# A change to a kernel

A Trainium2 kernel in Tile. Each change is traced through the code before it is run; then its result is given, and at the end why.

## The inputs

From the reference program:

~~~python
kernel_name = 'mk_seq_preln_d1_jaxref_r4_f6ece6'
~~~

The reference program's inputs, by name, type and shape:

~~~text
L0_attn_x: float32 [2, 2048, 256]
L0_attn_W1q: float32 [256, 256]
L0_attn_b1q: float32 [256]
L0_attn_W2q: float32 [256, 256]
L0_attn_b2q: float32 [256]
L0_attn_W1k: float32 [256, 256]
L0_attn_b1k: float32 [256]
L0_attn_W2k: float32 [256, 256]
L0_attn_b2k: float32 [256]
L0_attn_W1v: float32 [256, 256]
L0_attn_b1v: float32 [256]
L0_attn_W2v: float32 [256, 256]
L0_attn_b2v: float32 [256]
L0_attn_ln_w: float32 [256]
L0_attn_ln_b: float32 [256]
L0_ffn_tile_sigs: float32 [8, 32]
L0_ffn_W: float32 [8, 256, 256]
L0_ffn_b: float32 [8, 256]
~~~

## The kernel

This version passes the check below.

~~~python
from contextlib import ExitStack
import numpy as np
import concourse.bass as bass
import concourse.tile as tile
from concourse import mybir
from concourse.bass import ds
from concourse._compat import with_exitstack
F32 = mybir.dt.float32
FR = mybir.dt.float32r
I32 = mybir.dt.int32
BF = mybir.dt.bfloat16
AF = mybir.ActivationFunctionType
ALU = mybir.AluOpType
AX = mybir.AxisListType
PSUM = bass.MemoryType.PSUM
DRAM = bass.MemoryType.DRAM
P = 128
B, T, D = 2, 2048, 256
NT = T // P
NE = 8
NPOS = 32
GT = 4
GW = GT * P
NG = B * T // GW
GB = NG // B
FAHEAD, FSTART = 4, 6
EPS = 1e-5
SCALE = 1.0 / float(np.sqrt(np.float32(256 * 512)))
RW = 516
OOB = 1 << 20
SEGMENTS = [
    [(0, t) for t in range(NT)] + [(1, t) for t in range(NT // 2)],
    [(1, t) for t in range(NT // 2, NT)],
]
NBLK = [len(s) + NE - 1 for s in SEGMENTS]
C_ID, C_MASK, C_TRI, C_ONE, C_IE, C_MT, C_BI, C_PI, C_DG = 0, 128, 256, 384, 512, 520, 552, 592, 599
C_W = C_DG + 4
@with_exitstack
def tile_kernel(ctx: ExitStack, tc: tile.TileContext, x, wmlp, bcol, brow, sigT, peT, wffn, bffn, cst, rowid, out):
    nc = tc.nc
    pool = ctx.enter_context(tc.tile_pool(name="pool", bufs=1))
    ps = ctx.enter_context(tc.tile_pool(name="ps", bufs=5, space=PSUM))
    pso = ctx.enter_context(tc.tile_pool(name="pso", bufs=2, space=PSUM))
    pss = ctx.enter_context(tc.tile_pool(name="pss", bufs=1, space=PSUM))
    dram = ctx.enter_context(tc.tile_pool(name="dram", bufs=1, space=DRAM))
    ncnt = [0]
    def t_(shape, dt, tag, bufs=1, pl=None):
        ncnt[0] += 1
        return (pl or pool).tile(shape, dt, tag=tag, name=f"{tag}_{ncnt[0]}", bufs=bufs)
    def mm_ps():
        return t_([P, 512], F32, "mm", 5, ps)
    def split(hi_eng, lo_eng, src, hi, lo):
        if hi_eng is nc.scalar:
            nc.scalar.copy(hi, src)
        else:
            hi_eng.tensor_copy(hi, src)
        lo_eng.tensor_tensor(lo, src, hi, op=ALU.subtract)
    half = t_([P, 1], F32, "half")
    nc.gpsimd.memset(half, -0.5)
    warm = t_([P, 1], F32, "warm")
    nc.scalar.activation(warm, half, AF.Gelu)
    cs = t_([P, C_W], F32, "cs")
    ident = cs[:, C_ID : C_ID + P]
    maskT = cs[:, C_MASK : C_MASK + P]
    bc = t_([P, 10], F32, "bc")
    rows_bc = t_([P, 3, D], F32, "rbc")
    bvc, lnw, lnb = rows_bc[:, 0, :], rows_bc[:, 1, :], rows_bc[:, 2, :]
    now = [0]
    due = {}
    def later(n, f, *a):
        due.setdefault(now[0] + n, []).append((f, a))
    def slot(f, *a):
        for g_, b_ in due.pop(now[0], []):
            g_(*b_)
        f(*a)
        now[0] += 1
    def idle():
        pass
    wst, wh, wl = {}, {}, {}
    def load_w(m, eng):
        wst[m] = t_([P, 2, D], F32, "y", 4)
        eng.dma_start(wst[m], wmlp[m].rearrange("(k p) n -> p k n", p=P))
    def split_w(m):
        wh[m] = t_([P, 2, D], FR, f"wh{m}")
        wl[m] = t_([P, 2, D], FR, f"wl{m}")
        split(nc.scalar, nc.vector, wst[m], wh[m], wl[m])
    def rstd_of(mv, n):
        r = t_([P, n], F32, f"rstd{n}", 4)
        v = t_([P, n], F32, f"veps{n}", 4)
        nc.vector.tensor_scalar_add(v, mv[:, :, 1], EPS)
        nc.gpsimd.tensor_tensor(r, v, half.to_broadcast([P, n]), op=ALU.pow)
        return r
    def stats(src, mv):
        st = t_([P, 6], F32, "bst", 3)
        nc.vector.bn_stats(st, src)
        nc.vector.bn_aggr(mv, st)
    def mm6(po, lh, ll, rh, rl):
        seq = [(lh[0], rh[0]), (lh[1], rh[1]), (ll[0], rh[0]), (ll[1], rh[1]), (lh[0], rl[0]), (lh[1], rl[1])]
        for i, (a, b_) in enumerate(seq):
            nc.tensor.matmul(po, a, b_, start=i == 0, stop=i == 5)
    G = [dict() for _ in range(NG)]
    def load_x(g, per_chunk=False):
        xt = t_([P, GT, D], F32, "x", 2)
        src = x[g * GW : (g + 1) * GW, :].rearrange("(c p) d -> p c d", p=P)
        if per_chunk:
            for c in range(0, GT, 2):
                nc.sync.dma_start(xt[:, c : c + 2, :], src[:, c : c + 2, :])
        else:
            nc.sync.dma_start(xt, src)
        G[g]["x"] = xt
        G[g]["mv"] = t_([P, GT, 2], F32, "mv1", 2)
        G[g]["r"] = [None] * GT
        G[g]["xn"] = [None] * GT
        G[g]["xb"] = [None] * GT
    def ln1_stats(g, c, own=False):
        d = G[g]
        stats(d["x"][:, c, :], d["mv"][:, c, :])
        if own:
            d["r"][c] = rstd_of(d["mv"][:, c : c + 1, :], 1)[:, 0:1]
    def ln1_rstd(g):
        r4 = rstd_of(G[g]["mv"], GT)
        G[g]["r"] = [r4[:, c : c + 1] for c in range(GT)]
    def ln1_norm(g, c):
        d = G[g]
        d["xn"][c] = t_([P, D], F32, "xn", 4)
        nc.vector.tensor_scalar(
            d["xn"][c], d["x"][:, c, :], d["mv"][:, c, 0:1], d["r"][c], op0=ALU.subtract, op1=ALU.mult
        )
    def xb_of(g, c):
        d = G[g]
        d["xb"][c] = t_([P, D], F32, "xb", 6)
        nc.gpsimd.tensor_tensor(d["xb"][c], d["x"][:, c, :], lnb, op=ALU.add)
    def u_X(g, chunks=range(GT)):
        d = G[g]
        if "pT" not in d:
            d["pT"] = [mm_ps() for _ in range(2)]
        for c in chunks:
            for k in range(2):
                nc.tensor.transpose(d["pT"][k][:, c * P : (c + 1) * P], d["xn"][c][:, k * P : (k + 1) * P], ident)
        if chunks[-1] == GT - 1:
            d["xh"], d["xl"] = [], []
            for k in range(2):
                h = t_([P, GW], FR, "xh", 2)
                l = t_([P, GW], FR, "xl", 2)
                nc.scalar.copy(h, d["pT"][k])
                d["xh"].append(h)
                d["xl"].append(l)
            later(1, X_lo, g)
    def X_lo(g):
        d = G[g]
        for k in range(2):
            nc.vector.tensor_tensor(d["xl"][k], d["pT"][k], d["xh"][k], op=ALU.subtract)
    def u_L1(g, m, o):
        d = G[g]
        pm = mm_ps()
        osl = slice(o * P, (o + 1) * P)
        mm6(pm, [wh[m][:, k, osl] for k in range(2)], [wl[m][:, k, osl] for k in range(2)], d["xh"], d["xl"])
        h = t_([P, GW], FR, "hh", 4)
        l = t_([P, GW], FR, "hl", 4)
        h32 = t_([P, GW], F32, "f32", 4)
        b1 = bc[:, 2 * m + o : 2 * m + o + 1]
        nc.scalar.activation(h, pm, AF.Gelu, bias=b1)
        nc.scalar.activation(h32, pm, AF.Gelu, bias=b1)
        d.setdefault(("hh", m), []).append(h)
        d.setdefault(("hl", m), []).append(l)
        later(1, lambda: nc.vector.tensor_tensor(l, h32, h, op=ALU.subtract))
    def u_L2(g, m, o):
        d = G[g]
        pm = mm_ps()
        osl = slice(o * P, (o + 1) * P)
        mm6(
            pm,
            [wh[m][:, k, osl] for k in range(2)],
            [wl[m][:, k, osl] for k in range(2)],
            d[("hh", m - 3)],
            d[("hl", m - 3)],
        )
        r = t_([P, GW], F32, "q32" if m == 3 else "k32", 4 if m == 3 else 2)
        nc.scalar.activation(r, pm, AF.Identity, bias=bc[:, 2 * m + o : 2 * m + o + 1])
        d.setdefault("q" if m == 3 else "k", []).append(r)
    def u_KT(g, cp):
        d = G[g]
        pm = mm_ps()
        for j in range(2):
            c = cp * 2 + j
            for k in range(2):
                nc.tensor.transpose(pm[:, j * D + k * P : j * D + (k + 1) * P], d["k"][k][:, c * P : (c + 1) * P], ident)
        t32 = t_([P, 2, D], F32, "kt", 4)
        nc.scalar.copy(t32, pm.rearrange("p (j d) -> p j d", j=2))
        d.setdefault("kt", []).extend([t32[:, 0, :], t32[:, 1, :]])
    def u_SC(g):
        d = G[g]
        pm = mm_ps()
        for c in range(GT):
            csl = slice(c * P, (c + 1) * P)
            for k in range(2):
                nc.tensor.matmul(pm[:, csl], d["k"][k][:, csl], d["q"][k][:, csl], start=k == 0, stop=k == 1)
        s32 = t_([P, GT, P], F32, "s32", 2)
        d["s"] = s32
        later(
            1,
            lambda: nc.vector.tensor_tensor(
                s32, pm.rearrange("p (c i) -> p c i", c=GT), maskT.unsqueeze(1).to_broadcast([P, GT, P]), op=ALU.mult
            ),
        )
    def u_V(g, cp):
        d = G[g]
        pm = mm_ps()
        for j in range(2):
            csl = slice((cp * 2 + j) * P, (cp * 2 + j + 1) * P)
            mm6(
                pm[:, j * D : (j + 1) * D],
                [d[("hh", 2)][k][:, csl] for k in range(2)],
                [d[("hl", 2)][k][:, csl] for k in range(2)],
                [wh[5][:, k, :] for k in range(2)],
                [wl[5][:, k, :] for k in range(2)],
            )
        t32 = t_([P, 2, D], F32, "v32", 4)
        d.setdefault("v", []).extend([t32[:, 0, :], t32[:, 1, :]])
        later(
            1,
            lambda: nc.vector.scalar_tensor_tensor(
                t32,
                pm.rearrange("p (j d) -> p j d", j=2),
                SCALE,
                bvc.unsqueeze(1).to_broadcast([P, 2, D]),
                op0=ALU.mult,
                op1=ALU.add,
            ),
        )
    state = {}
    def u_PV(g, c):
        d = G[g]
        t = (g % GB) * GT + c
        po = t_([P, D], F32, "po", 2, pso)
        csl = slice(c * P, (c + 1) * P)
        nc.tensor.matmul(po, d["s"][:, c, :], d["v"][c], start=True, stop=t == 0)
        if t > 0:
            for k in range(2):
                nc.tensor.matmul(po, d["q"][k][:, csl], state["S"][:, k, :], start=False, stop=k == 1)
        p = dict(po=po, t=t, b=g // GB, g=g, c=c)
        post_0(p)
        later(1, post_1, p)
        later(2, post_2, p)
        later(3, post_3, p)
    def u_ST(g, c):
        d = G[g]
        t = (g % GB) * GT + c
        if t == NT - 1:
            return
        if t == 0:
            state["ps"] = t_([P, 2, D], F32, "st", 1, pss)
        for k in range(2):
            nc.tensor.matmul(
                state["ps"][:, k, :],
                d["kt"][c][:, k * P : (k + 1) * P],
                d["v"][c],
                start=t == 0 and k == 0,
                stop=True,
                skip_group_check=True,
            )
        state["S"] = t_([P, 2, D], F32, "S", 2)
        nc.scalar.copy(state["S"], state["ps"])
    def post_0(p):
        t = p["t"]
        br = p["br"] = t_([P, D], F32, "br", 3)
        if p["b"] == 0:
            nc.gpsimd.indirect_dma_start(
                out=br,
                out_offset=None,
                in_=bffn,
                in_offset=bass.IndirectOffsetOnAxis(ap=R["ix"][:, t : t + 1], axis=0),
                bounds_check=NE - 1,
                oob_is_err=False,
            )
            nc.sync.dma_start(bstage[t * P : (t + 1) * P, :], br)
        else:
            nc.sync.dma_start(br, bstage[t * P : (t + 1) * P, :])
    def post_1(p):
        mv = t_([P, 1, 2], F32, "mvo", 3)
        stats(p["po"], mv[:, 0, :])
        p["r"] = rstd_of(mv, 1)
        p["u"] = t_([P, D], F32, "u", 2)
        nc.vector.scalar_tensor_tensor(p["u"], p["po"], mv[:, 0, 0:1], lnw, op0=ALU.subtract, op1=ALU.mult)
    def post_2(p):
        x1 = p["x1"] = t_([P, D], F32, "x1", 2)
        nc.vector.scalar_tensor_tensor(x1, p["u"], p["r"][:, 0:1], G[p["g"]]["xb"][p["c"]], op0=ALU.mult, op1=ALU.add)
        mv = p["mv"] = t_([P, 1, 2], F32, "mvp", 3)
        stats(x1, mv[:, 0, :])
        p["r2"] = rstd_of(mv, 1)
        rw = p["rw"] = t_([P, RW], F32, "rw", 3)
        gt = p["b"] * NT + p["t"]
        nc.vector.tensor_copy(rw[:, 2 * D : RW].bitcast(I32), R["rid"][:, gt : gt + 1].to_broadcast([P, RW - 2 * D]))
        nc.gpsimd.tensor_tensor(rw[:, 0:D], x1, p["br"], op=ALU.add)
    def post_3(p):
        rw = p["rw"]
        nc.vector.tensor_scalar(
            rw[:, D : 2 * D], p["x1"], p["mv"][:, 0, 0:1], p["r2"][:, 0:1], op0=ALU.subtract, op1=ALU.mult
        )
        seg, pos = where[(p["b"], p["t"])]
        scatter_row(seg, rw, R["slot"][seg][:, pos : pos + 1])
    def scatter_row(seg, row, sl):
        ii = nc.gpsimd.indirect_dma_start(
            out=srt[seg],
            out_offset=bass.IndirectOffsetOnAxis(ap=sl, axis=0),
            in_=row,
            in_offset=None,
            bounds_check=NBLK[seg] * P - 1,
            oob_is_err=False,
        )
        tc.declare_no_dep(ii.ins, group=f"srt{seg}", reason="every row is written once")
        tc.add_to_no_dep_group(f"srt{seg}", ii.ins)
    where = {}
    for s, sg in enumerate(SEGMENTS):
        for i, bt in enumerate(sg):
            where[bt] = (s, i)
    R = dict(rid=t_([P, B * NT], I32, "rid"), slot=[], pad=[], be=[])
    srt = [dram.tile([NBLK[s] * P, RW], F32, tag=f"srt{s}", name=f"srt{s}") for s in range(len(SEGMENTS))]
    bstage = dram.tile([T, D], F32, tag="bstage", name="bstage")
    zt = t_([P, RW], F32, "zt")
    sg = t_([P, NE], F32, "sg")
    pe_t = t_([P, GW], F32, "pe_t")
    def route_loads():
        nc.scalar.dma_start(sg, sigT)
        nc.scalar.dma_start(pe_t, peT)
        nc.gpsimd.memset(zt[:, : 2 * D], 0.0)
        nc.gpsimd.memset(zt[:, 2 * D : RW].bitcast(I32), OOB)
    def u_route():
        s1 = t_([P, NE], F32, "s1")
        s2 = t_([P, NE], F32, "s2")
        s4 = t_([P, 4, NE], F32, "s4")
        nc.vector.tensor_scalar(s1, sg, 0.0, None, op0=ALU.is_gt)
        nc.vector.tensor_scalar(s2, sg, 0.0, None, op0=ALU.is_lt)
        nc.vector.tensor_tensor(s1, s1, s2, op=ALU.subtract)
        nc.vector.tensor_tensor(
            s4,
            s1.unsqueeze(1).to_broadcast([P, 4, NE]),
            cs[:, C_DG : C_DG + 4].unsqueeze(2).to_broadcast([P, 4, NE]),
            op=ALU.mult,
        )
        pm = mm_ps()
        for i in range(4):
            nc.tensor.matmul(
                pm[:, i * 4 * NE : (i + 1) * 4 * NE],
                pe_t[:, i * P : (i + 1) * P],
                s4.rearrange("p q e -> p (q e)"),
                start=True,
                stop=True,
            )
        R["pm"] = pm
    def route_idx():
        sc = t_([P, NT, NE], F32, "sc")
        nc.vector.tensor_copy(
            sc.rearrange("p (q i) e -> p q i e", i=4),
            R["pm"][:, : NT * NE].rearrange("p (i q e) -> p q i e", q=4, e=NE),
        )
        yield
        mx = t_([P, NT], F32, "mx")
        nc.vector.tensor_reduce(mx, sc, axis=AX.X, op=ALU.max)
        yield
        eq = t_([P, NT, NE], F32, "eq")
        nc.vector.tensor_tensor(eq, sc, mx.unsqueeze(2).to_broadcast([P, NT, NE]), op=ALU.is_ge)
        yield
        ie = cs[:, C_IE : C_IE + NE]
        nc.vector.tensor_tensor(eq, eq, ie.unsqueeze(1).to_broadcast([P, NT, NE]), op=ALU.mult)
        yield
        mi = t_([P, NT], F32, "mi")
        nc.vector.tensor_reduce(mi, eq, axis=AX.X, op=ALU.min)
        yield
        oh = t_([P, NT, NE], F32, "oh")
        nc.vector.tensor_tensor(
            oh, mi.unsqueeze(2).to_broadcast([P, NT, NE]), ie.unsqueeze(1).to_broadcast([P, NT, NE]), op=ALU.is_equal
        )
        R["oh"] = oh
        yield
        ix = t_([P, NT], F32, "ix")
        nc.vector.tensor_scalar_add(ix, mi, float(NE))
        ixi = t_([P, NT], I32, "ixi")
        nc.vector.tensor_copy(ixi, ix)
        R["ix"] = ixi
    def u_rank():
        oh = R["oh"]
        W_ = NT * NE
        pm = mm_ps()
        ohf = oh.rearrange("p t e -> p (t e)")
        nc.tensor.matmul(pm[:, 0:W_], cs[:, C_TRI : C_TRI + P], ohf, start=True, stop=True)
        nc.tensor.matmul(pm[:, W_ : 2 * W_], cs[:, C_ONE : C_ONE + P], ohf, start=True, stop=True)
        R["rp"] = pm
    def route_rank():
        rk = t_([P, 2, NT, NE], F32, "rk")
        nc.vector.tensor_copy(rk, R["rp"][:, : 2 * NT * NE].rearrange("p (a t e) -> p a t e", a=2, e=NE))
        R["rk"] = rk
    def route_seg(s):
        sgm, oh, rk = SEGMENTS[s], R["oh"], R["rk"]
        n = len(sgm)
        nb = NBLK[s]
        pa = t_([P, n, NE], F32, "r_pa")
        pb = t_([P, n, NE], F32, "r_pb")
        rks = t_([P, n, NE], F32, "r_rks")
        ohs = t_([P, n, NE], F32, "r_ohs")
        i = 0
        while i < n:
            j = i
            while j + 1 < n and sgm[j + 1][1] == sgm[j][1] + 1:
                j += 1
            a, w = sgm[i][1], j + 1 - i
            nc.vector.tensor_copy(pa[:, i : i + w, :], rk[:, 1, a : a + w, :])
            nc.vector.tensor_tensor(
                rks[:, i : i + w, :], rk[:, 0, a : a + w, :], rk[:, 1, a : a + w, :], op=ALU.subtract
            )
            nc.vector.tensor_copy(ohs[:, i : i + w, :], oh[:, a : a + w, :])
            i = j + 1
        yield
        st = 1
        while st < n:
            nc.vector.tensor_copy(pb[:, :st, :], pa[:, :st, :])
            nc.vector.tensor_tensor(pb[:, st:, :], pa[:, st:, :], pa[:, : n - st, :], op=ALU.add)
            pa, pb = pb, pa
            yield
            st *= 2
        yield
        cnt = pa[:, n - 1, :]
        gt = t_([P, NE, n], F32, "r_gt")
        nc.vector.tensor_tensor(
            gt,
            cnt.unsqueeze(2).to_broadcast([P, NE, n]),
            cs[:, C_MT : C_MT + n].unsqueeze(1).to_broadcast([P, NE, n]),
            op=ALU.is_gt,
        )
        yield
        nbk = t_([P, NE], F32, "r_nbk")
        nc.vector.tensor_reduce(nbk, gt, axis=AX.X, op=ALU.add)
        yield
        ea = t_([P, NE], F32, "r_ea")
        eb = t_([P, NE], F32, "r_eb")
        nc.vector.tensor_copy(ea, nbk)
        for st in (1, 2, 4):
            nc.vector.tensor_copy(eb[:, :st], ea[:, :st])
            nc.vector.tensor_tensor(eb[:, st:], ea[:, st:], ea[:, : NE - st], op=ALU.add)
            ea, eb = eb, ea
            yield
        nc.vector.tensor_tensor(eb, ea, nbk, op=ALU.subtract)
        yield
        nc.vector.tensor_tensor(rks, rks, pa, op=ALU.add)
        yield
        nc.vector.scalar_tensor_tensor(
            rks, eb.unsqueeze(1).to_broadcast([P, n, NE]), float(P), rks, op0=ALU.mult, op1=ALU.add
        )
        yield
        nc.vector.tensor_tensor(rks, rks, ohs, op=ALU.mult)
        yield
        sf = t_([P, n], F32, "r_sf")
        nc.vector.tensor_reduce(sf, rks, axis=AX.X, op=ALU.add)
        yield
        si = t_([P, n], I32, f"si{s}")
        nc.vector.tensor_copy(si, sf)
        R["slot"].append(si)
        yield
        npad = NE - 1
        cn = t_([P, NE], F32, "r_cn")
        nc.vector.tensor_copy(cn, cnt)
        pd = t_([P, NE], F32, "r_pd")
        nc.vector.scalar_tensor_tensor(pd, nbk, float(P), cn, op0=ALU.mult, op1=ALU.subtract)
        pin = pd
        for st in (1, 2, 4):
            pn = t_([P, NE], F32, f"r_pn{st}")
            nc.vector.tensor_copy(pn[:, :st], pin[:, :st])
            nc.vector.tensor_tensor(pn[:, st:], pin[:, st:], pin[:, : NE - st], op=ALU.add)
            pin = pn
            yield
        nc.vector.tensor_tensor(pd, pin, pd, op=ALU.subtract)
        yield
        pq = t_([P, npad, NE], F32, "r_pq")
        pi = cs[:, C_PI : C_PI + npad]
        nc.vector.tensor_tensor(
            pq,
            pd.unsqueeze(1).to_broadcast([P, npad, NE]),
            pi.unsqueeze(2).to_broadcast([P, npad, NE]),
            op=ALU.is_le,
        )
        yield
        nc.vector.tensor_tensor(pq, pq, cn.unsqueeze(1).to_broadcast([P, npad, NE]), op=ALU.mult)
        yield
        pf = t_([P, npad], F32, "r_pf")
        nc.vector.tensor_reduce(pf, pq, axis=AX.X, op=ALU.add)
        nc.vector.tensor_tensor(pf, pf, pi, op=ALU.add)
        yield
        pint = t_([P, npad], I32, f"pint{s}")
        nc.vector.tensor_copy(pint, pf)
        R["pad"].append(pint)
        yield
        le = t_([1, nb, NE], F32, "r_le")
        nc.vector.tensor_tensor(
            le,
            ea[0:1, :].unsqueeze(1).to_broadcast([1, nb, NE]),
            cs[0:1, C_BI : C_BI + nb].unsqueeze(2).to_broadcast([1, nb, NE]),
            op=ALU.is_le,
        )
        yield
        be = t_([1, nb], F32, "r_be")
        nc.vector.tensor_reduce(be, le, axis=AX.X, op=ALU.add)
        nc.vector.tensor_scalar(be, be, float(NE - 1), float(D), op0=ALU.min, op1=ALU.mult)
        bi = t_([1, nb], I32, f"bi{s}")
        nc.vector.tensor_copy(bi, be)
        R["be"].append(bi)
    def step(gen, n=1):
        for _ in range(n):
            next(gen, None)
    fh = t_([P, 2, NE, D], FR, "fh")
    fl = t_([P, 2, NE, D], FR, "fl")
    fst = {}
    def ffn_load(e):
        fst[e] = t_([P, 2, D], F32, "y", 4)
        nc.sync.dma_start(fst[e], wffn[e].rearrange("(k p) n -> p k n", p=P))
    def ffn_split(e):
        split(nc.scalar, nc.vector, fst[e], fh[:, :, e, :], fl[:, :, e, :])
    def F_load(f):
        s, b0 = f["s"], f["b0"]
        n = f["n"] = min(2, NBLK[s] - b0)
        f["bt"] = t_([P, 2, RW], F32, "fb", FAHEAD)
        nc.sync.dma_start(f["bt"][:, :n, :], srt[s][b0 * P : (b0 + n) * P, :].rearrange("(j p) c -> p j c", p=P))
    def u_FT(f):
        n, bt = f["n"], f["bt"]
        pT = mm_ps()
        for j in range(n):
            for k in range(2):
                nc.tensor.transpose(
                    pT[:, (j * 2 + k) * P : (j * 2 + k + 1) * P], bt[:, j, D + k * P : D + (k + 1) * P], ident
                )
        f["xh"] = t_([P, 512], FR, "fxh", 2)
        f["xl"] = t_([P, 512], FR, "fxl", 2)
        nc.scalar.copy(f["xh"][:, : n * D], pT[:, : n * D])
        later(
            1,
            lambda: nc.vector.tensor_tensor(
                f["xl"][:, : n * D], pT[:, : n * D], f["xh"][:, : n * D], op=ALU.subtract
            ),
        )
    def u_FM(f):
        n, bt, s, b0 = f["n"], f["bt"], f["s"], f["b0"]
        pm = mm_ps()
        for j in range(n):
            e = nc.values_load(
                R["be"][s][0:1, b0 + j : b0 + j + 1],
                engines=(mybir.EngineType.PE,),
                min_val=0,
                max_val=(NE - 1) * D,
                skip_runtime_bounds_check_because="limited to the last expert where it is computed",
            )
            mm6(
                pm[:, j * D : (j + 1) * D],
                [f["xh"][:, (j * 2 + k) * P : (j * 2 + k + 1) * P] for k in range(2)],
                [f["xl"][:, (j * 2 + k) * P : (j * 2 + k + 1) * P] for k in range(2)],
                [fh[:, k, :, :].rearrange("p e o -> p (e o)")[:, ds(e, D)] for k in range(2)],
                [fl[:, k, :, :].rearrange("p e o -> p (e o)")[:, ds(e, D)] for k in range(2)],
            )
        f["pm"] = pm
        later(1, F_out, f)
    def F_out(f):
        n, bt = f["n"], f["bt"]
        y = t_([P, 2, D], F32, "y", 4)
        ix = t_([P, 2], I32, "fix", 8)
        nc.vector.tensor_copy(ix[:, :n], bt[:, :n, 2 * D].bitcast(I32))
        nc.vector.tensor_tensor(
            y[:, :n, :], f["pm"][:, : n * D].rearrange("p (j d) -> p j d", d=D), bt[:, :n, 0:D], op=ALU.add
        )
        for j in range(n):
            ii = nc.gpsimd.indirect_dma_start(
                out=out,
                out_offset=bass.IndirectOffsetOnAxis(ap=ix[:, j : j + 1], axis=0),
                in_=y[:, j, :],
                in_offset=None,
                bounds_check=B * T - 1,
                oob_is_err=False,
            )
            tc.declare_no_dep(ii.ins, group="out", reason="every token has a row of its own")
            tc.add_to_no_dep_group("out", ii.ins)
        if f["next"]:
            F_load(f["next"])
    seg_end = {s: (sg_[-1][0] * NT + sg_[-1][1]) // GT for s, sg_ in enumerate(SEGMENTS)}
    blocks = {s: [dict(s=s, b0=b0) for b0 in range(0, NBLK[s], 2)] for s in seg_end}
    def expert_units(fs):
        u = []
        for i, f in enumerate(fs):
            f["next"] = fs[i + FAHEAD] if i + FAHEAD < len(fs) else None
            u.append((u_FT, f))
            if i > 0:
                u.append((u_FM, fs[i - 1]))
        u.append((u_FM, fs[-1]))
        return u
    def spread(a, b):
        r, j = [], 0
        for i, x_ in enumerate(a):
            r.append(x_)
            while j < len(b) and (j + 1) * (len(a) + 1) <= (i + 1) * (len(b) + 1):
                r.append(b[j])
                j += 1
        return r + b[j:]
    wz = t_([P, P], BF, "wz")
    nc.gpsimd.memset(wz, 0.0)
    wps = [None]
    def warm_up(n):
        for _ in range(n):
            nc.tensor.matmul(wps[0][:, :P], wz, wz, start=True, stop=True)
    with tc.manual_schedule():
        wps[0] = t_([P, D], F32, "po", 2, pso)
        warm_up(36)
        load_x(0, True)
        nc.scalar.dma_start(cs[:, 0:P], cst[:, 0:P])
        load_w(1, nc.scalar)
        load_w(0, nc.sync)
        nc.scalar.dma_start(bc, bcol)
        route_loads()
        nc.sync.dma_start(cs[:, P:], cst[:, P:])
        load_w(4, nc.sync)
        nc.scalar.activation(warm, half, AF.Gelu)
        ln1_stats(0, 0, True)
        ln1_stats(0, 1, True)
        ln1_norm(0, 0)
        ln1_stats(0, 2, True)
        ln1_norm(0, 1)
        ln1_stats(0, 3, True)
        split_w(1)
        ln1_norm(0, 2)
        ln1_norm(0, 3)
        fpend = []
        gi, gs = route_idx(), [route_seg(0), route_seg(1)]
        for it in range(-1, NG):
            n, g = it + 1, it
            M = []
            if n < NG:
                M = [(u_L1, n, 1, 0), (u_L1, n, 1, 1), (u_L1, n, 0, 0), (u_L1, n, 0, 1), (u_L2, n, 4, 0)]
                M += [(u_L2, n, 4, 1), (u_L1, n, 2, 0), (u_L1, n, 2, 1), (u_L2, n, 3, 0), (u_L2, n, 3, 1)]
                M += [(u_KT, n, 0), (u_KT, n, 1), (u_V, n, 0)]
                if n + 1 < NG:
                    M += [(u_X, n + 1)]
                M += [(u_V, n, 1), (u_SC, n)]
            A = []
            if g >= 0:
                for c in range(GT):
                    A.append([(u_PV, g, c), (u_ST, g, c)])
            side = {}
            def beside(i, f, *a):
                side.setdefault(i, []).append((f, a))
            if it == -1:
                M.insert(0, (u_X, 0, (0, 1)))
                M.insert(1, (u_X, 0, (2, 3)))
                M.insert(4, (u_route,))
                M.insert(9, (u_rank,))
                beside(3, split_w, 0)
                beside(4, nc.sync.dma_start, rows_bc, brow.unsqueeze(0).to_broadcast([P, 3, D]))
                beside(4, load_w, 2, nc.sync)
                beside(5, split_w, 4)
                beside(5, nc.sync.dma_start, R["rid"], rowid)
                beside(5, load_w, 3, nc.sync)
                beside(6, load_x, 1)
                beside(6, load_w, 5, nc.sync)
                beside(6, step, gi, 4)
                beside(7, step, gi, 4)
                beside(8, split_w, 2)
                beside(9, nc.vector.tensor_scalar_mul, bvc, bvc, SCALE)
                beside(10, split_w, 3)
                beside(10, route_rank)
                for i in range(10):
                    beside(11 + i, step, gs[0], 3)
                beside(12, split_w, 5)
            if n < NG:
                for c, i in enumerate((5, 6, 11, 14) if it >= 0 else (8, 9, 10, 11)):
                    beside(i, xb_of, n, c)
                if n + 1 < NG:
                    if it >= 0:
                        beside(0, load_x, n + 1)
                    o = 11 if it >= 0 else 9
                    for c in range(GT):
                        beside(o + c, ln1_stats, n + 1, c)
                        beside(o + 5 + c // 2, ln1_norm, n + 1, c)
                    beside(o + 3, ln1_rstd, n + 1)
            if it in (0, 1):
                for i in range(4):
                    e = 4 * it + i
                    beside(5 * i, ffn_load, e)
                    beside(5 * i + 4, ffn_split, e)
            if it == 2:
                for i in range(20):
                    beside(i, step, gs[1], 2)
            if it in (2, 3):
                for i in range(NE - 1):
                    beside(2 * i, lambda s, j: scatter_row(s, zt, R["pad"][s][:, j : j + 1]), it - 2, i)
            units = []
            if M:
                for i, u in enumerate(M):
                    units.append(u)
                    if A and i in (1, 4, 7, 11):
                        units += A.pop(0)
            units += [u for a in A for u in a]
            for s, e_ in seg_end.items():
                if it == e_ + 1:
                    fpend = expert_units(blocks[s])
                    for i in range(FAHEAD):
                        beside(FSTART + i, F_load, blocks[s][i])
            if fpend:
                k = min(len(fpend), 16 if M else 4)
                fu, fpend = fpend[:k], fpend[k:]
                units = units[:10] + spread(units[10:], fu) if M else spread(units, fu)
            for i, u in enumerate(units):
                for f, a in side.pop(i, []):
                    f(*a)
                slot(*u)
            for i in sorted(side):
                for f, a in side[i]:
                    f(*a)
        for i, u in enumerate(fpend):
            slot(*u)
        for s, e_ in seg_end.items():
            if e_ + 1 >= NG:
                while due:
                    slot(idle)
                for f in blocks[s][:FAHEAD]:
                    F_load(f)
                for u in expert_units(blocks[s]):
                    slot(*u)
        while due:
            slot(idle)
_DIV = [
    "0x1.0000000000000p+0", "0x1.1feb340000000p-1", "0x1.43d1360000000p-2", "0x1.6c310e0000000p-3",
    "0x1.9999980000000p-4", "0x1.ccab820000000p-5", "0x1.030dc40000000p-5", "0x1.235a740000000p-6",
    "0x1.47ae140000000p-7", "0x1.7089340000000p-8", "0x1.9e7c660000000p-9", "0x1.d22a500000000p-10",
    "0x1.0624dc0000000p-10", "0x1.26d4280000000p-11", "0x1.4b96c00000000p-12", "0x1.74eea60000000p-13",
]
def _consts():
    c = np.zeros((P, C_W), np.float32)
    c[:, C_ID : C_ID + P] = np.eye(P)
    i = np.arange(P)
    c[:, C_MASK : C_MASK + P] = i[:, None] <= i[None, :]
    c[:, C_TRI : C_TRI + P] = i[:, None] < i[None, :]
    c[:, C_ONE : C_ONE + P] = 1.0
    c[:, C_IE : C_IE + NE] = np.arange(NE) - NE
    c[:, C_MT : C_MT + 32] = np.arange(32) * P
    c[:, C_DG : C_DG + 4] = i[:, None] // NPOS == np.arange(4)
    c[:, C_PI : C_PI + NE - 1] = np.arange(NE - 1)[None, :] * P + i[:, None]
    c[:, C_BI : C_BI + 40] = np.arange(40)
    rowid = (np.arange(B * NT)[None, :] * P + i[:, None]).astype(np.int32)
    div = np.array([float.fromhex(h) for h in _DIV], np.float32)
    ang = np.arange(T, dtype=np.float32)[:, None] * div
    pe = np.zeros((T, NPOS), np.float32)
    pe[:, 0::2] = np.sin(ang)
    pe[:, 1::2] = np.cos(ang)
    return c, rowid, pe.reshape(4, GW, NPOS).transpose(0, 2, 1).reshape(P, GW)
def kernel(**inputs):
    import concourse.bacc as _bacc
    from concourse.bass_utils import run_bass_kernel_spmd as _run
    a = {k: np.asarray(v) for k, v in inputs.items()}
    L = lambda n: a["L0_attn_" + n]
    cst, rowid, peT = _consts()
    arrays = {
        "x": L("x").reshape(B * T, D),
        "wmlp": np.stack([L("W1q"), L("W1k"), L("W1v"), L("W2q"), L("W2k"), L("W2v")]),
        "bcol": np.stack([L(n).reshape(2, P) for n in ("b1q", "b1k", "b1v", "b2q", "b2k")]).reshape(10, P).T,
        "brow": np.stack([L("b2v"), L("ln_w"), L("ln_b")]),
        "sigT": np.tile(a["L0_ffn_tile_sigs"].T, (4, 1)),
        "peT": peT,
        "wffn": a["L0_ffn_W"].transpose(0, 2, 1),
        "bffn": a["L0_ffn_b"],
        "cst": cst,
        "rowid": rowid,
    }
    arrays = {k: np.ascontiguousarray(v) for k, v in arrays.items()}
    nc = _bacc.Bacc("TRN2", target_bir_lowering=False, num_devices=1)
    args = [
        nc.dram_tensor(k, v.shape, mybir.dt.from_np(v.dtype), kind="ExternalInput").ap() for k, v in arrays.items()
    ]
    args.append(nc.dram_tensor("out", (B * T, D), F32, kind="ExternalOutput").ap())
    with tile.TileContext(nc) as tc:
        tile_kernel(tc, *args)
    r = _run(nc, [arrays], core_ids=[0])
    return r.results[0]["out"].reshape(B, T, D)
~~~

## The check

Each version is built for the chip and then run in the instruction-level simulator with its race detector on. The run must end, and the outputs must be finite and agree with the reference within bounds. A version can fail by a data race, a semaphore race, a deadlock, NaN or inf, wrong values, a read of memory that it has not written, or a refusal by the build. The simulator fills memory that was never written with NaN and refuses most reads of bytes that still belong to an earlier tile. Tile gives a tile its slot at its first write; tiles of one tag take their slots in the order in which the code first writes them, while other ready work may be reordered; a deadlock over slots is found when the kernel is built.

## Change 1, to the kernel above

~~~diff
--- before.py
+++ after.py
@@ -65,17 +65,20 @@
     bc = t_([P, 10], F32, "bc")
     rows_bc = t_([P, 3, D], F32, "rbc")
     bvc, lnw, lnb = rows_bc[:, 0, :], rows_bc[:, 1, :], rows_bc[:, 2, :]
-    now = [0]
-    due = {}
-    def later(n, f, *a):
-        due.setdefault(now[0] + n, []).append((f, a))
+    now = [0.0]
+    due = []
+    COST = {"u_X": 0.87, "u_KT": 0.44, "u_SC": 1.75, "u_ST": 0.87, "u_FT": 0.44, "u_route": 0.9, "u_rank": 0.9}
+    def later(dt, f, *a):
+        due.append((now[0] + dt, len(due), f, a))
+        due.sort(key=lambda e: e[:2])
+    def run_due(t):
+        while due and due[0][0] <= t:
+            _, _, f, a = due.pop(0)
+            f(*a)
     def slot(f, *a):
-        for g_, b_ in due.pop(now[0], []):
-            g_(*b_)
+        run_due(now[0])
+        now[0] += COST.get(f.__name__, 1.3)
         f(*a)
-        now[0] += 1
-    def idle():
-        pass
     wst, wh, wl = {}, {}, {}
     def load_w(m, eng):
         wst[m] = t_([P, 2, D], F32, "y", 4)
@@ -145,11 +148,9 @@
                 nc.scalar.copy(h, d["pT"][k])
                 d["xh"].append(h)
                 d["xl"].append(l)
-            later(1, X_lo, g)
-    def X_lo(g):
-        d = G[g]
-        for k in range(2):
-            nc.vector.tensor_tensor(d["xl"][k], d["pT"][k], d["xh"][k], op=ALU.subtract)
+                later(0.7 + 0.5 * k, X_lo, l, d["pT"][k], h)
+    def X_lo(l, x_, h):
+        nc.vector.tensor_tensor(l, x_, h, op=ALU.subtract)
     def u_L1(g, m, o):
         d = G[g]
         pm = mm_ps()
@@ -163,7 +164,7 @@
         nc.scalar.activation(h32, pm, AF.Gelu, bias=b1)
         d.setdefault(("hh", m), []).append(h)
         d.setdefault(("hl", m), []).append(l)
-        later(1, lambda: nc.vector.tensor_tensor(l, h32, h, op=ALU.subtract))
+        later(1.4, lambda: nc.vector.tensor_tensor(l, h32, h, op=ALU.subtract))
     def u_L2(g, m, o):
         d = G[g]
         pm = mm_ps()
@@ -198,7 +199,7 @@
         s32 = t_([P, GT, P], F32, "s32", 2)
         d["s"] = s32
         later(
-            1,
+            0.1,
             lambda: nc.vector.tensor_tensor(
                 s32, pm.rearrange("p (c i) -> p c i", c=GT), maskT.unsqueeze(1).to_broadcast([P, GT, P]), op=ALU.mult
             ),
@@ -218,7 +219,7 @@
         t32 = t_([P, 2, D], F32, "v32", 4)
         d.setdefault("v", []).extend([t32[:, 0, :], t32[:, 1, :]])
         later(
-            1,
+            0.1,
             lambda: nc.vector.scalar_tensor_tensor(
                 t32,
                 pm.rearrange("p (j d) -> p j d", j=2),
@@ -239,10 +240,9 @@
             for k in range(2):
                 nc.tensor.matmul(po, d["q"][k][:, csl], state["S"][:, k, :], start=False, stop=k == 1)
         p = dict(po=po, t=t, b=g // GB, g=g, c=c)
-        post_0(p)
-        later(1, post_1, p)
-        later(2, post_2, p)
-        later(3, post_3, p)
+        later(0.1, post_1, p)
+        later(1.6, post_2, p)
+        later(3.6, post_3, p)
     def u_ST(g, c):
         d = G[g]
         t = (g % GB) * GT + c
@@ -261,10 +261,13 @@
             )
         state["S"] = t_([P, 2, D], F32, "S", 2)
         nc.scalar.copy(state["S"], state["ps"])
-    def post_0(p):
-        t = p["t"]
-        br = p["br"] = t_([P, D], F32, "br", 3)
-        if p["b"] == 0:
+    brs = {}
+    def bias_row(gt):
+        if gt >= B * NT:
+            return
+        br = brs[gt] = t_([P, D], F32, "br", 3)
+        t = gt % NT
+        if gt < NT:
             nc.gpsimd.indirect_dma_start(
                 out=br,
                 out_offset=None,
@@ -291,7 +294,7 @@
         rw = p["rw"] = t_([P, RW], F32, "rw", 3)
         gt = p["b"] * NT + p["t"]
         nc.vector.tensor_copy(rw[:, 2 * D : RW].bitcast(I32), R["rid"][:, gt : gt + 1].to_broadcast([P, RW - 2 * D]))
-        nc.gpsimd.tensor_tensor(rw[:, 0:D], x1, p["br"], op=ALU.add)
+        nc.gpsimd.tensor_tensor(rw[:, 0:D], x1, brs.pop(gt), op=ALU.add)
     def post_3(p):
         rw = p["rw"]
         nc.vector.tensor_scalar(
@@ -299,6 +302,12 @@
         )
         seg, pos = where[(p["b"], p["t"])]
         scatter_row(seg, rw, R["slot"][seg][:, pos : pos + 1])
+        bias_row(p["b"] * NT + p["t"] + 2)
+        if pads and p["g"] > 0:
+            pads.pop(0)()
+    pads = []
+    def pad_row(s_, i):
+        pads.append(lambda: scatter_row(s_, zt, R["pad"][s_][:, i : i + 1]))
     def scatter_row(seg, row, sl):
         ii = nc.gpsimd.indirect_dma_start(
             out=srt[seg],
@@ -531,7 +540,7 @@
         f["xl"] = t_([P, 512], FR, "fxl", 2)
         nc.scalar.copy(f["xh"][:, : n * D], pT[:, : n * D])
         later(
-            1,
+            0.75,
             lambda: nc.vector.tensor_tensor(
                 f["xl"][:, : n * D], pT[:, : n * D], f["xh"][:, : n * D], op=ALU.subtract
             ),
@@ -555,7 +564,7 @@
                 [fl[:, k, :, :].rearrange("p e o -> p (e o)")[:, ds(e, D)] for k in range(2)],
             )
         f["pm"] = pm
-        later(1, F_out, f)
+        later(0.1, F_out, f)
     def F_out(f):
         n, bt = f["n"], f["bt"]
         y = t_([P, 2, D], F32, "y", 4)
@@ -631,10 +640,10 @@
             if n < NG:
                 M = [(u_L1, n, 1, 0), (u_L1, n, 1, 1), (u_L1, n, 0, 0), (u_L1, n, 0, 1), (u_L2, n, 4, 0)]
                 M += [(u_L2, n, 4, 1), (u_L1, n, 2, 0), (u_L1, n, 2, 1), (u_L2, n, 3, 0), (u_L2, n, 3, 1)]
-                M += [(u_KT, n, 0), (u_KT, n, 1), (u_V, n, 0)]
+                M += [(u_KT, n, 0), (u_KT, n, 1)]
                 if n + 1 < NG:
                     M += [(u_X, n + 1)]
-                M += [(u_V, n, 1), (u_SC, n)]
+                M += [(u_V, n, 0), (u_V, n, 1), (u_SC, n)]
             A = []
             if g >= 0:
                 for c in range(GT):
@@ -661,6 +670,8 @@
                 beside(9, nc.vector.tensor_scalar_mul, bvc, bvc, SCALE)
                 beside(10, split_w, 3)
                 beside(10, route_rank)
+                beside(14, bias_row, 0)
+                beside(15, bias_row, 1)
                 for i in range(10):
                     beside(11 + i, step, gs[0], 3)
                 beside(12, split_w, 5)
@@ -670,7 +681,7 @@
                 if n + 1 < NG:
                     if it >= 0:
                         beside(0, load_x, n + 1)
-                    o = 11 if it >= 0 else 9
+                    o = 5 if it >= 0 else 9
                     for c in range(GT):
                         beside(o + c, ln1_stats, n + 1, c)
                         beside(o + 5 + c // 2, ln1_norm, n + 1, c)
@@ -683,9 +694,9 @@
             if it == 2:
                 for i in range(20):
                     beside(i, step, gs[1], 2)
-            if it in (2, 3):
+            if it in (0, 2):
                 for i in range(NE - 1):
-                    beside(2 * i, lambda s, j: scatter_row(s, zt, R["pad"][s][:, j : j + 1]), it - 2, i)
+                    beside(len(M) + 5, pad_row, it // 2, i)
             units = []
             if M:
                 for i, u in enumerate(M):
@@ -713,14 +724,12 @@
             slot(*u)
         for s, e_ in seg_end.items():
             if e_ + 1 >= NG:
-                while due:
-                    slot(idle)
+                run_due(now[0] + 99)
                 for f in blocks[s][:FAHEAD]:
                     F_load(f)
                 for u in expert_units(blocks[s]):
                     slot(*u)
-        while due:
-            slot(idle)
+        run_due(now[0] + 99)
 _DIV = [
     "0x1.0000000000000p+0", "0x1.1feb340000000p-1", "0x1.43d1360000000p-2", "0x1.6c310e0000000p-3",
     "0x1.9999980000000p-4", "0x1.ccab820000000p-5", "0x1.030dc40000000p-5", "0x1.235a740000000p-6",
~~~

### Trace

1. The diff, hunk by hunk.
 - Scheduler: `now` becomes a float clock and `due` a list sorted by time. `slot` runs `run_due(now[0])`, adds the unit's cost, then calls the unit. `idle` is removed.
 - `u_X`: one deferred `X_lo` per half, at 0.7 and 1.2; tag `xl` (2 buffers), PSUM tag `mm`.
 - `u_L1`: the low part `hl` is deferred by 1.4.
 - `u_SC`, `u_V`: `s32` and `v32` writes deferred by 0.1.
 - `u_PV`: `post_0` is dropped; `post_1` to `post_3` at 0.1, 1.6, 3.6.
 - `post_0` becomes `bias_row`, filling `brs` (tag `br`, 3 buffers), called two tokens-tiles ahead. `post_2` pops it.
 - `post_3`: calls `bias_row` and drains `pads`, a new list of pad scatters.
 - `u_FT`, `u_FM`: deferrals 0.75 and 0.1.
 - Main loop: both `u_V` after `u_X`; layer-norm side work at 5 instead of 11; two `bias_row` calls at 14 and 15; pads queued in iterations 0 and 2; final drains by `run_due(now[0] + 99)`.

2. The clock. The order in `slot` is `run_due(now[0])`, `now[0] += COST...`, `f(*a)`. A `later(dt, ...)` called inside a unit therefore falls due at that unit's end plus `dt`. The next slot begins with `now[0]` equal to that same end. Any positive `dt` misses it, so deferred work is emitted at the earliest after one further unit. The old code computed the due index before the increment, so `later(1, ...)` ran just before the next unit. Question for every deferral: does the unit immediately following consume the result?

3. `u_L1` to `u_L2`. In a group the order is L1(1,0), L1(1,1), L1(0,0), L1(0,1), L2(4,0). Let L1(1,1) end at E; its `hl` falls due at E+1.4. The next units begin at E and E+1.3, and L2(4,0) begins at E+2.6 at the earliest. `run_due` in that slot emits the subtraction before the matmuls that read `d[("hl", 1)]`. Pairs m=0 and m=2 have more distance still. This order holds.

4. `u_X` in a steady iteration. For `it >= 0` the tail is `u_X(n+1)`, `u_V(n,0)`, `u_V(n,1)`, `u_SC`. With X ending at E, the halves are due at E+0.7 and E+1.2. The slot of `u_V(n,1)` starts no earlier than E+1.3 and emits both, ahead of the next iteration's first `u_L1`. For groups 1 and up the halves are written in time.

5. `u_X` in the prologue, `it == -1`. `M.insert(0, (u_X, 0, (0, 1)))`, `M.insert(1, (u_X, 0, (2, 3)))` and `M.insert(4, (u_route,))` give X, X, L1(0,1,0), L1(0,1,1), route and so on. `A` is empty because `g` is -1, and `fpend` is empty, so `units` is `M` unchanged.
 - Slot 0: now 0 becomes 0.87. `chunks[-1]` is 1, so no copies are made.
 - Slot 1: now 0.87 becomes 1.74. `chunks[-1]` is 3, so `nc.scalar.copy(h, d["pT"][k])` writes both `xh`, and `later(0.7 + 0.5 * k, X_lo, l, d["pT"][k], h)` sets due times 2.44 and 2.94.
 - Slot 2: `run_due(1.74)` finds 2.44 first and emits nothing. Then `u_L1(0, 1, 0)` calls `mm6(pm, ..., d["xh"], d["xl"])`.
 - Slot 3 starts at 3.04 and only there are both `X_lo` emitted.

6. Does anything else write group 0's `xl` before slot 2? The only writer in the code is `X_lo`; `u_X` merely creates the tile with `t_([P, GW], FR, "xl", 2)`. The side work at index 2 is empty, since the earliest `beside` entries for this iteration are at 3, and side calls do not advance `now` anyway. Nothing calls `run_due` in between.

7. Could dependency tracking turn the order round? Dependencies are derived from access history as instructions are recorded. The two matmuls `(lh[0], rl[0])` and `(lh[1], rl[1])` are recorded first, so the later subtraction can only become a write after a read; the reader has no producer to wait for. The tiles are the first two of tag `xl`, so no earlier group's bytes stand there, and the tiles have not even had a first write. The read is of memory that was never written, filled with NaN in the simulator. It is certain on every schedule.

8. `bias_row`. `R["ix"]` is set when `gi` has been stepped past its six yields; four steps at index 6 and four at 7 suffice, before index 14. `brs.pop(gt)` for tiles 0 and 1 finds the entries of indices 14 and 15. For later tiles, `post_3` of tile t comes 3.6 after its PV; tile t+2's `post_2` comes at least two PV-plus-ST pairs (4.34) plus 1.6 later, so the key exists even in the last iteration, where no main units stand between. Live `br` tiles stay within three.

9. Other 0.1 deferrals. `u_SC` ends an iteration without expert units, and the next starts with two L1 units before a PV, so `s32` is written. Iteration 6 has expert units: `units[10:]` holds 14 entries and 16 are spread among them. At the last of the 14, 14*17/15 is 15.87, so 15 are placed and one follows `u_SC`; its cost of at least 0.44 lets `s32` be emitted before iteration 7's PV. `u_FT` to `u_FM`: within `expert_units` the FT of block i is followed by FM of block i-1, so `xl` of block i has a unit in between. Only the final FM follows FM of the block before it, after the last FT, which again leaves one unit of 1.3 against 0.75.

10. Pads: `pads.pop(0)()` is guarded by `if pads`, and its `R["pad"]` lookup is late-bound, so it is evaluated after the step that fills it. Seven entries per segment drain within later posts.

11. Weighing. The prologue's first `u_L1` reads both `xl` tiles before their only writer is recorded, and it does so before any expert or post stage runs. Nothing earlier in the build or run was found to stop it. The forecast is a failure by a read of unwritten memory; a refusal over the tile without a slot, or NaN in the result, would be the same fault seen elsewhere.

Verdict before the run: it reads memory that it has not written, or goes out of bounds (chance of passing: 4 in 100).

### Result

The version read memory that it had not written, or went out of bounds.

~~~text
RuntimeError: Attempt to read data for sbuf tensor xl_40_195 (id: 42) accessed memory that's uninitialized
~~~

## Trying a fix

Step 5 found it: `xl_40_195` is a group 0 `xl` tile, read before the subtractions due at 2.44 and 2.94. Step 9 missed the same slip in the last segment: FT0, FT1, FM0 run back to back, so FM0 starts 0.44 after FT0 ends, before 0.75.

~~~diff
--- before.py
+++ after.py
@@ -149,5 +149,8 @@
                 d["xh"].append(h)
                 d["xl"].append(l)
-                later(0.7 + 0.5 * k, X_lo, l, d["pT"][k], h)
+                if g == 0:
+                    X_lo(l, d["pT"][k], h)
+                else:
+                    later(0.7 + 0.5 * k, X_lo, l, d["pT"][k], h)
     def X_lo(l, x_, h):
         nc.vector.tensor_tensor(l, x_, h, op=ALU.subtract)
@@ -541,5 +544,5 @@
         nc.scalar.copy(f["xh"][:, : n * D], pT[:, : n * D])
         later(
-            0.75,
+            0.4,
             lambda: nc.vector.tensor_tensor(
                 f["xl"][:, : n * D], pT[:, : n * D], f["xh"][:, : n * D], op=ALU.subtract
~~~

Group 0 now records both subtractions inside `u_X`, before the first `u_L1`. With 0.4, the low part of block 0 falls due before FM0 starts at 0.44, and later blocks have a longer unit between. No tile or buffer is added, and both PSUM tiles of group 0 are released sooner. The remaining risk is a fault elsewhere in the retimed posts, pads or buffer order; a recount of their distances found none. Chance of passing: 88 in 100.

The patched version passed the check.

The run confirms that the patched version passes, though not on a chip. The patch cures the fault: group 0's subtractions now precede the first `u_L1`. It gives up their delay, and 0.4 moves an expert subtraction one slot earlier where a unit costing 0.44 follows. The `0.4` hunk was not run alone, so its need rests on the recount. A `run_due(now[0] + 99)` before block 0's `u_FM` would serve there too; the `run_due(now[0])` that `slot` already calls does not reach work due later than the slot's start.

## Why change 1 failed

The deciding rule is that dependencies follow recorded order, so a read recorded before any write has no producer. `slot` emits due work, adds the cost and only then calls the unit.

The old kernel was protected by `due.pop(now[0], [])`, which ran the work before the very next unit.

A chip would be harmed: the matmul would take whatever bytes lie there as the low part.

The trace in hindsight. Step 5 decided it, with step 6 excluding any other writer.

Step 9 is false in three places.
- "`units[10:]` holds 14 entries": 15 main plus 8 PV/ST units make 23, so 13, and 13*17/14 is 15.79.
- "one follows `u_SC`": 14 expert units precede it, so two follow; `s32` is still in time.
- "FT of block i is followed by FM of block i-1, so `xl` of block i has a unit in between": for block 0 that unit is FT1, which is too short in segment 1's final loop, so the trace missed the fault there. The patched version does not have it.

The result settles that the build accepts such a tile and that the simulator refuses the read itself.

To carry over. When deferred writes move from unit counts to a time clock, compare each delay with the summed cost of the units between producer and first consumer, separately for prologue, first block and tail orders.
